# A change to a kernel

A Trainium2 kernel in raw Bass. Each change is traced through the code before it is run; then its result is given, and at the end why.

## The inputs

From the reference program:

~~~python
kernel_name = 'mk_gnn_resnorm_d4_gnn_r32_f1d2d3'
~~~

The reference program's inputs, by name, type and shape:

~~~text
x: float32 [3125, 64]
src: int32 [100000]
dst: int32 [100000]
edge_type_32: int32 [100000]
L0_gnn_W1a: float32 [64, 128]
L0_gnn_b1a: float32 [128]
L0_gnn_W1b: float32 [128, 128]
L0_gnn_b1b: float32 [128]
L0_gnn_W2a: float32 [128, 128]
L0_gnn_b2a: float32 [128]
L0_gnn_W2b: float32 [128, 64]
L0_gnn_b2b: float32 [64]
L1_gnn_relation_emb: float32 [32, 64]
L1_gnn_W: float32 [128, 64]
L2_gnn_W: float32 [64, 64]
L2_gnn_att_src: float32 [64]
L2_gnn_att_dst: float32 [64]
L2_gnn_bias: float32 [64]
L2_gnn_W_ih: float32 [192, 64]
L2_gnn_W_hh: float32 [192, 64]
L2_gnn_b_ih: float32 [192]
L2_gnn_b_hh: float32 [192]
L3_gnn_W0: float32 [3, 64, 128]
L3_gnn_b0: float32 [128]
L3_gnn_W1: float32 [3, 128, 128]
L3_gnn_b1: float32 [128]
L3_gnn_W2: float32 [3, 128, 128]
L3_gnn_b2: float32 [128]
L3_gnn_W3: float32 [3, 128, 64]
L3_gnn_b3: float32 [64]
L3_gnn_ln_g: float32 [3, 128]
L3_gnn_ln_b: float32 [3, 128]
~~~

## The kernel

This version passes the check below. Parts that the changes do not touch are left out, as marked.

~~~python
import numpy as np
from contextlib import ExitStack
import concourse.bass as bass
from concourse import mybir
F32, F16, BF16 = mybir.dt.float32, mybir.dt.float16, mybir.dt.bfloat16
I32 = mybir.dt.int32
ALU = mybir.AluOpType
ACT = mybir.ActivationFunctionType
AXX = mybir.AxisListType.X
P = 128
N, D, E, NREL = 3125, 64, 100000, 32
NB = -(-N // P)
NPAD = NB * P
NT = -(-E // P)
TG = 4
NG = -(-NT // TG)
TP = NG * TG
RB = -(-NT // P)
LAST = E - (NT - 1) * P
# ... lines 20 to 25 stand in the diff
BSTEPS = NG + NB - 1
LO = 2048.0
BIG = 1.0e30
EPS = 1e-5
SLOPE = 0.2
HELD = 6
# ... lines 32 to 35 left out
CW = 4
CHUNKS = -(-NB // CW)
PEN = 5
G3W = 3 * D
class Signal:
    def __init__(self, sem, step):
        self.sem, self.step, self.base = sem, step, 0
    def at(self, i=0):
        return self.base + (i + 1) * self.step
    def close(self, n):
        self.base += n * self.step
class Order:
    def __init__(self, eng, sem):
        self.eng, self.sem, self.n = eng, sem, 0
# ... lines 50 to 55 left out
class Kit:
    def __init__(self, nc, ctx):
        self.nc, self.ctx = nc, ctx
        self.pe, self.dve, self.act, self.pool, self.sp = nc.tensor, nc.vector, nc.scalar, nc.gpsimd, nc.sync
        self.known = {}
        self.V = Order(self.dve, ctx.enter_context(nc.semaphore("vector_order")))
        self.A = Order(self.act, ctx.enter_context(nc.semaphore("scalar_order")))
        self.G = Order(self.pool, ctx.enter_context(nc.semaphore("gpsimd_order")))
        self.stages = [(e, Order(e, ctx.enter_context(nc.semaphore(n + "_stage"))))
                       for e, n in ((self.pe, "tensor"), (self.dve, "vector"), (self.act, "scalar"), (self.pool, "gpsimd"))]
    def sig(self, name, step=1):
        if name not in self.known:
            self.known[name] = Signal(self.ctx.enter_context(self.nc.semaphore(name)), step)
        return self.known[name]
    def meet(self, names):
        engines = [{"pe": self.pe, "dve": self.dve, "act": self.act, "pool": self.pool, "sp": self.sp}[n] for n in names.split()]
        ends = [(o.sem, o.mark(e.drain())) for e, o in self.stages if e in engines]
        for e in engines:
            for sem, n in ends:
                e.wait_ge(sem, n)
class Names:
    pass
def carver(arena, start=0):
    at = [start]
    def carve(name, shape, dt):
        size = int(np.prod(shape[1:])) * mybir.dt.size(dt) // 2
        size += size % 2
        flat = arena[0:shape[0], at[0]:at[0] + size]
        at[0] += size
        flat = flat if dt == F16 else flat.bitcast(dt)
        axes = "abcd"[:len(shape) - 1]
        if len(shape) == 2:
            return flat
        return flat.rearrange(f"p ({' '.join(axes)}) -> p {' '.join(axes)}", **dict(zip(axes, shape[1:])))
    carve.at = lambda: at[0]
    return carve
def load_row(k, eng, row, least, most):
    return k.nc.values_load_multi_w_load_instructions(
        row, engines=[eng.engine], min_val=least, max_val=most,
        skip_runtime_bounds_check_because="the walk's steps stay in range by how they are counted")[1]
def constants(k, sb, first, cst):
    iota_i = first("iota_i", [P, 512], I32)
    pcol_i = first("pcol_i", [P, 1], I32)
    cst.iota = sb("iota", [P, 256], F32)
    cst.pcol = sb("pcol", [P, 1], F32)
    cst.iota16 = sb("iota16", [P, NB * WIN], F16)
    cst.ident = sb("ident", [P, P], F32)
    cst.ident16 = sb("ident16", [P, P], F16)
    cst.ones = sb("ones", [P, P], F32)
    iota_made = k.sig("iota_made")
    def on_pool(pool):
        pool.iota(iota_i[:, :], pattern=[[1, 512]], base=0, channel_multiplier=0)
        pool.iota(pcol_i[:, :], pattern=[[0, 1]], base=0, channel_multiplier=1).then_inc(iota_made.sem, 1)
    def on_dve(dve):
        dve.wait_ge(iota_made.sem, 1)
# ... lines 111 to 118 left out
    k.meet("pe dve act pool sp")
def rank_edges(k, sb, cst, psum, dram, arena, S):
    names = (("src", NPAD), ("dst", NPAD), ("edge_type_32", 0))
# ... lines 122 to 150 stand in the diff
        for m, (name, _) in enumerate(names):
            r = raw[name]
            sp.wait_ge(pad_set.sem, pad_set.at(m))
# ... lines 154 to 166 stand in the diff
            dve.wait_ge(edges_in.sem, edges_in.at(8))
            if m:
                dve.wait_ge(cols_turned.sem, cols_turned.at(m * RB - 1))
            dve.tensor_copy(rows_f[:, :, :], raw[name][:, :, :]).then_inc(cols_cast.sem, 1)
            if m == 0:
                dve.wait_ge(cols_copied.sem, cols_copied.at(RB - 1))
                V(dve.tensor_copy(col_i[:, 0, :], src_f[:, :]))
                V(dve.tensor_scalar(col_i[:, 1, :], col_i[:, 0, :], 7, None, ALU.logical_shift_right))
                dve.tensor_copy(src_a[:, :], col_i[:, 1, :])
                V(dve.tensor_copy(src_a16[:, :], col_i[:, 1, :]))
# ... lines 177 to 183 stand in the diff
                dve.wait_ge(tile_counts.sem, tile_counts.at(it))
                if it:
                    dve.wait_ge(scanned.sem, scanned.at(it - 1))
                dve.tensor_tensor_scan(flat[:, c:c + n], psum[it % 3][:, 0:n], zero[:, 0:n],
                                       flat[:, c - 1:c] if it else 0.0, ALU.add, ALU.add).then_inc(scanned.sem, 1)
            if 1 <= it <= len(wide):
                c, n = wide[it - 1]
                dve.wait_ge(scanned.sem, scanned.at(it - 1))
                dve.tensor_tensor(mine[:, it % 3, 0:n], flat[:, c:c + n], psum[3 + (it - 1) % 3][:, 0:n], ALU.add).then_inc(added.sem, 1)
# ... lines 193 to 210 stand in the diff
        V(dve.tensor_scalar(col_i[:, 1, :], col_i[:, 0, :], WIN - 1, None, ALU.bitwise_and))
# ... lines 212 to 218 stand in the diff
            for blk in range(RB):
                j = m * RB + blk
                if j >= 2:
                    pe.wait_ge(cols_copied.sem, cols_copied.at(j - 2))
                pe.transpose(psum[6 + j % 2][:, 0:P], rows_f[:, blk, :], cst.ident[:, :]).then_inc(cols_turned.sem, 1)
        for i, (c, n) in enumerate(wide):
            pe.wait_ge(one_made.sem, one_made.at((c + n - 1) // TP))
            if i >= 3:
                pe.wait_ge(scanned.sem, scanned.at(i - 3))
                pe.wait_ge(added.sem, added.at(i - 3))
            pe.matmul(psum[i % 3][:, 0:n], ones16[:, :], flat_hot[:, c:c + n], start=True, stop=True)
            pe.matmul(psum[3 + i % 3][:, 0:n], later[:, :], flat_hot[:, c:c + n], start=True, stop=True).then_inc(tile_counts.sem, 1)
    def on_act(act):
        for m in range(3):
            for blk in range(RB):
                j = m * RB + blk
# ... lines 235 to 250 stand in the diff
    on_act(k.act)
# ... lines 252 to 267 stand in the diff
    V = k.V
    def on_dve(dve):
        dve.tensor_tensor(c_row[0:1, 1:ng], first[0:1, tg:TP:tg], cst.iota16[0:1, 1:ng], ALU.add)
        dve.memset(c_row[0:1, 0:1], 0.0).then_inc(row_made.sem, 1)
        for blk in range(blocks):
# ... lines 273 to 275 left out
        for blk in range(blocks):
            V(dve.tensor_scalar(le[:, :], c_all[:, :], step[:, blk:blk + 1], None, ALU.is_le))
            V(dve.tensor_reduce(count[:, blk:blk + 1], le[:, :], axis=AXX, op=ALU.add))
        dve.drain().then_inc(counted.sem, 1)
        dve.wait_ge(turned.sem, turned.at())
        dve.tensor_scalar(count_t[:, :], psum[0][0:blocks, 0:P], -1.0, None, ALU.add).then_inc(copied.sem, 1)
        dve.wait_ge(moved.sem, moved.at(blocks - 1))
        for blk in range(blocks):
            ins = dve.tensor_tensor(j_row[0:1, blk * P:(blk + 1) * P], cst.iota[0:1, 0:P], g_row[0:1, blk * P:(blk + 1) * P], ALU.subtract)
# ... lines 285 to 291 stand in the diff
        pe.wait_ge(counted.sem, counted.at())
        pe.transpose(psum[0][0:blocks, 0:P], count[:, :], cst.ident[:, :]).then_inc(turned.sem, 1)
    def on_sp(sp):
        sp.wait_ge(copied.sem, copied.at())
        for blk in range(blocks):
            sp.dma_start(g_row[0:1, blk * P:(blk + 1) * P], count_t[blk:blk + 1, :]).then_inc(moved.sem, 16)
# ... lines 298 to 304 left out
def load_nodes(k, x, src, arena):
    padded, nodes_in = k.sig("nodes_padded"), k.sig("nodes_in", 16)
    cut = NB * NPAD * 5 // 8
    def on_dve(dve):
        dve.memset(x[:, NB - 1, :], 0.0).then_inc(padded.sem, 1)
        dve.wait_ge(nodes_in.sem, nodes_in.at(1))
        dve.memset(arena[:, 0:cut], 0.0)
    def on_sp(sp):
        sp.wait_ge(padded.sem, padded.at())
        sp.dma_start(x[:, 0:NB - 1, :], src[0:(NB - 1) * P].rearrange("(a b) d -> b a d", b=P)).then_inc(nodes_in.sem, 16)
        sp.dma_start(x[0:N - (NB - 1) * P, NB - 1, :], src[(NB - 1) * P:N]).then_inc(nodes_in.sem, 16)
    def on_act(act):
        act.wait_ge(nodes_in.sem, nodes_in.at(1))
        act.memzero(arena[:, cut:])
    on_dve(k.dve)
    on_sp(k.sp)
# ... lines 321 to 392 stand in the diff
        ins = pe.matmul(bank[:, 0:w], A[:, a, J * P:(J + 1) * P], parts[:, a, :], start=(a == 0),
                        stop=(a == NB - 1 and itself is None))
    if itself is not None:
        ins = pe.matmul(bank[:, 0:w], itself, parts[:, J, :], start=False, stop=True)
# ... lines 397 to 399 left out
    V = k.V
# ... lines 401 to 410 left out
def layer_norm(k, x, out, work, stat, f, eps=EPS):
    dve, act, V = k.dve, k.act, k.V
    nb = x.shape[1]
    mean, var = stat[:, 0, 0:nb], stat[:, 1, 0:nb]
    wide = lambda s: s.unsqueeze(2).to_broadcast([P, nb, f])
    centred, squared, ready = k.sig("norm_centred"), k.sig("norm_squared"), k.sig("root_in")
    V(dve.tensor_reduce(mean, x, axis=AXX, op=ALU.add))
# ... lines 418 to 422 left out
    V(dve.tensor_reduce(var, work, axis=AXX, op=ALU.add))
# ... lines 424 to 429 left out
    for it in range(n + max(lags)):
# ... lines 431 to 499 left out
def layer_gin(k, sb, cst, psum, dram, A, x):
    w1a, w1b = sb("w1a", [D, P], F32), sb("w1b", [P, P], F32)
    w2a, w2b = sb("w2a", [P, P], F32), sb("w2b", [P, D], F32)
    bias = sb("gin_bias", [P, 2], F32)
# ... lines 504 to 562 left out
    for s in (high, rest_made, lows):
        s.close(NB)
    k.meet("dve act pe sp")
# ... lines 566 to 592 stand in the diff
    own = carve("own_scores", [P, NB, NREL], F32)
    ht = carve("ht", [D, 2, P], F32)
    filled, turned, copied = k.sig("table_filled"), k.sig("nodes_turned"), k.sig("nodes_copied")
    made, evac, out = k.sig("nodes_made"), k.sig("table_evac"), k.sig("table_out", 16)
    parted, lessened = k.sig("table_parted"), k.sig("table_lessened")
    def on_pe(pe):
        for stage, i in lagged(NB, (0, 1)):
            if stage == 0:
                if i >= 2:
                    pe.wait_ge(copied.sem, copied.at(i - 2))
                pe.transpose(psum[i % 2][0:D, 0:P], h_in[:, i, :], cst.ident[:, :]).then_inc(turned.sem, 1)
            else:
                pe.wait_ge(copied.sem, copied.at(i))
                if i >= 4:
                    pe.wait_ge(filled.sem, filled.at(i - 4))
                pe.matmul(psum[2 + i % 4][:, 0:2 * NREL], ht[:, i % 2, :], scores_w, start=True, stop=True).then_inc(made.sem, 1)
# ... lines 609 to 635 left out
        sp.dma_start(dram["table"].rearrange("(a b) c -> b a c", b=P), rows).then_inc(out.sem, 16)
# ... lines 637 to 658 left out
    pairs, lane = carve("lane_pairs", [P, 2, 2, P], F32), carve("lane", [P, 2, P], F32)
    now, fade = carve("largest_now", [P, 4], F32), carve("fade", [P, 4], F32)
    tiles = [min(TG, NT - g * TG) for g in range(NG)]
    tails = [k.sig(f"tails{r}", 16) for r in range(8)]
    step_cols, hot_made, turned, own_made = k.sig("step_columns"), k.sig("own_hot"), k.sig("own_turned"), k.sig("own_copied")
# ... lines 664 to 666 left out
    kept, gaps, weighed, summed, added, counts = k.sig("most_kept"), k.sig("sum_gap"), k.sig("sum_weights"), k.sig("block_summed"), k.sig("block_added"), k.sig("degree_added")
    landed = lambda g: tails[g % 8].at(sum(tiles[g % 8:g + 1:8]) - 1)
    row = lambda t, at: t[:, bass.ds(at, 1), :].rearrange("p o c -> p (o c)")
    scores, lookups, lanes, rows, sums = psum[0:2], psum[2:4], psum[4], psum[5], psum[6:8]
    def on_pool(pool):
        for g in range(NG):
            if g >= 8:
                pool.wait_ge(tails[g % 8].sem, landed(g - 8))
            if g >= RG:
                pool.wait_ge(summed.sem, summed.at(g - RG + NB - 1))
            for t in range(tiles[g]):
                j = g * TG + t
                pool.indirect_dma_start(ring[:, j % (RG * TG), :], None, dram["table"],
                                        bass.IndirectOffsetOnAxis(ap=S.dst_i[:, j:j + 1], axis=0)).then_inc(tails[g % 8].sem, 16)
    def on_pe(pe):
        at_j, at_r = {}, {}
# ... lines 683 to 726 left out
        at_g, at_j, at_h = {}, {}, {}
# ... lines 728 to 769 left out
        at_j, at_a = {}, {}
# ... lines 771 to 864 left out
def attention_hop(k, arena, start, cst, psum, dram, S, scores_w, x, ent, h_in, hop):
# ... lines 866 to 868 left out
    at = carve.at()
# ... lines 870 to 874 left out
    dve, V = k.dve, k.V
    part, square = acc[:, :, 0:D], carver(arena, rest)("squares", [P, NB, D], F32)
# ... lines 877 to 895 left out
def layer_attention(k, cst, psum, dram, arena, x, S, keep):
    dve, pe, act, sp = k.dve, k.pe, k.act, k.sp
    region = (HELD * NPAD)
    spilled, restored = k.sig("adjacency_spilled", 16), k.sig("adjacency_restored", 16)
# ... lines 900 to 907 stand in the diff
    S.step_typ = keep("step_typ", [P, BSTEPS, TG], BF16)
    S.step_count = keep("step_count", [P, BSTEPS], F32)
    scores_w = keep("scores_w", [D, 2 * NREL], F32)
    first = carver(arena, region)
# ... lines 912 to 914 left out
    cst.minus_block = keep("minus_block", [P, NB], F32)
    cst.iota_st = keep("iota_st", [P, P, TG], BF16)
    cst.iota_rel = keep("iota_rel", [P, TG, NREL], BF16)
    cst.ident_b = keep("ident_b", [P, P], BF16)
    relation_in, turned, copied, made = k.sig("weights_in", 16), k.sig("nodes_turned"), k.sig("nodes_copied"), k.sig("nodes_made")
# ... lines 920 to 942 left out
        V = k.V
# ... lines 944 to 963 left out
    room = lambda st: (lambda name, shape, dt: st.enter_context(k.nc.sbuf_tensor(name, shape, dt)))
# ... lines 965 to 971 left out
def gat_attention(k, sb, cst, psum, dram, A, x, gat):
# ... lines 973 to 976 left out
    far = sb("gat_far", [P, 1], F32)
    restored = k.sig("adjacency_restored", 16)
    V = k.V
# ... lines 980 to 983 left out
        turned, copied, made, kept = k.sig("nodes_turned"), k.sig("nodes_copied"), k.sig("nodes_made"), k.sig("gat_kept")
# ... lines 985 to 1025 left out
    with ExitStack() as st:
        pen = st.enter_context(k.nc.sbuf_tensor("gat_penalty", [P, PEN, CW * P], F32))
        low = st.enter_context(k.nc.sbuf_tensor("gat_low", [P, 2, CW * P], F32))
# ... lines 1029 to 1072 left out
    rows = sb("gat_rows", [P, 2, 2, CW * P], F32)
# ... lines 1074 to 1079 left out
    steps = [(c, a) for c in range(CHUNKS) for a in range(NB)]
# ... lines 1081 to 1163 left out
    bias = sb("gat_bias", [P, D], F32)
# ... lines 1165 to 1171 left out
    V = k.V
# ... lines 1173 to 1175 left out
    turned, copied, made = k.sig("nodes_turned"), k.sig("nodes_copied"), k.sig("nodes_made")
# ... lines 1177 to 1243 left out
        part = gate[:, :, 0:D]
# ... lines 1245 to 1260 left out
    dve, pe, act, sp, V = k.dve, k.pe, k.act, k.sp, k.V
# ... lines 1262 to 1268 left out
    whole = [carver(r)("whole", [P, NB, P], F32) for r in part_room]
    cst.dinv = [root[:, i, :] for i in range(5)]
# ... lines 1271 to 1298 left out
    wide = w_now[:, :, 0:D]
# ... lines 1300 to 1313 left out
    ins = None
# ... lines 1315 to 1324 left out
    V = k.V
    w_in, gain_in, w_made = k.sig("weights_in", 16), k.sig("cheb_gain_in", 16), k.sig("cheb_w_made")
    summed, taken, h_turned, turned = k.sig("block_gathered"), k.sig("cheb_taken"), k.sig("nodes_turned"), k.sig("cheb_turned")
    copied, scaled_made, high, rest, low = k.sig("nodes_copied"), k.sig("cheb_scaled"), k.sig("split_high"), k.sig("split_rest"), k.sig("split_low")
# ... lines 1329 to 1342 left out
    wide = lambda c, n, m=P: c.unsqueeze(2).to_broadcast([P, n, m])
# ... lines 1344 to 1554 left out
    def on_pool(pool):
        def shift(q):
            layer, hop, c = turns[q]
            f, n = CHEB_CHUNKS[c]
            v, i = y[:, f:f + n, :], half(layer, c)
            if c == 0:
                pool.wait_ge(gain_in.sem, gain_in.at(2 * layer + 1))
            pool.wait_ge(normed.sem, normed.at(i))
            k.G(pool.tensor_tensor(v, v, along(gain[:, 0, :], n), ALU.mult))
            pool.tensor_tensor(v, v, along(gain[:, 1, :], n), ALU.add).then_inc(shifted.sem, 1)
        def scale(q):
            layer, hop, c = turns[q]
            f, n = CHEB_CHUNKS[c]
            i, work = half(layer, c), work_of(c, n)
            if layer < LAYERS - 1:
                pool.wait_ge(y_made.sem, y_made.at(i))
                pool.tensor_tensor(work, y[:, f:f + n, :], wide(cst.dinv[0][:, f:f + n], n), ALU.mult).then_inc(y_scaled.sem, 1)
                pool.wait_ge(y_high.sem, y_high.at(i))
                pool.tensor_tensor(work, work, broad[0][:, f:f + n, 0:P], ALU.subtract).then_inc(y_rest.sem, 1)
        for q, (layer, hop, c) in enumerate(turns):
            if hop:
                if c:
                    scale(q - 1)
                shift(q)
                if c == NC - 1:
                    scale(q)
# ... lines 1581 to 1595 left out
def cheb_last(k, rings, cst, psum, A, y, parts, w_now, b_all):
# ... lines 1597 to 1602 left out
    V = k.V
    weights, w_made = k.sig("weights_in", 16), k.sig("cheb_w_made")
    turned, copied, made, outs = k.sig("nodes_turned"), k.sig("nodes_copied"), k.sig("nodes_made"), k.sig("block_out")
# ... lines 1606 to 1681 left out
    def on_dve(dve):
        for q, (hop, c) in enumerate(turns):
            f, n = CHEB_CHUNKS[c]
            wide = lambda m: cst.dinv[m][:, f:f + n].unsqueeze(2).to_broadcast([P, n, D])
            both = psum[2][:, 0:n * P].rearrange("p (n c) -> p n c", n=n)
            now = t[:, 0:n, :]
# ... lines 1688 to 1718 left out
def store(k, x, out):
    done = k.sig("result_out", 16)
    k.sp.dma_start(out[0:(NB - 1) * P].rearrange("(a b) d -> b a d", b=P), x[:, 0:NB - 1, :]).then_inc(done.sem, 16)
    k.sp.dma_start(out[(NB - 1) * P:N], x[0:N - (NB - 1) * P, NB - 1, :]).then_inc(done.sem, 16)
    k.sp.wait_ge(done.sem, done.at(1))
def build(nc, dram, out):
    with ExitStack() as ctx:
        k = Kit(nc, ctx)
        cst, S = Names(), Names()
        def room(stack):
            return lambda name, shape, dt: stack.enter_context(nc.sbuf_tensor(name, shape, dt))
        sb = room(ctx)
        psum = [ctx.enter_context(nc.psum_tensor(f"bank{i}", [P, 512], F32)) for i in range(8)]
        arena = sb("adjacency", [P, NB * NPAD], F16)
        A = arena[:, :].rearrange("b (a n) -> b a n", a=NB)
        x_room = sb("x_nodes", [P, NB * D * 2], F16)
        x = carver(x_room)("x", [P, NB, D], F32)
        cst.stat = sb("stat", [P, 4, NB], F32)
        S.degree = sb("degree", [P, NB], F32)
# ... lines 1738 to 1757 stand in the diff
                layer_gin(k, room(st), cst, psum, dram, A, x)
        with ExitStack() as st:
# ... lines 1760 to 1765 left out
        store(k, x, out)
def scratch(nc, dram):
# ... lines 1768 to 1774 stand in the diff
          "L2_gnn_W", "L2_gnn_att_src", "L2_gnn_att_dst", "L2_gnn_bias", "L2_gnn_W_ih", "L2_gnn_W_hh", "L2_gnn_b_ih",
          "L2_gnn_b_hh",
# ... lines 1777 to 1784 left out
    arrays, dram = {}, {}
# ... lines 1786 to 1788 left out
        dram[name] = nc.dram_tensor("in_" + name, a.shape, _mybir.dt.from_np(a.dtype), kind="ExternalInput").ap()
# ... lines 1790 to 1794 left out
~~~

## The check

Each version is built for the chip and then run in the instruction-level simulator with its race detector on. The run must end, and the outputs must be finite and agree with the reference within bounds. A version can fail by a data race, a semaphore race, a deadlock, NaN or inf, wrong values, a read of memory that it has not written, or a refusal by the build. The simulator fills memory that was never written with NaN and refuses most reads of bytes that still belong to an earlier tile.

## Change 1, to the kernel above

~~~diff
--- before.py
+++ after.py
@@ -20,6 +20,8 @@
 WIN = 16
 NWIN = NPAD // WIN
 TGA = 2
+SLOTS = 5
+MAGIC = 12582912.0
 AHEAD = 8
 NGA = -(-NT // TGA)
 ASTEPS = NGA + NWIN - 1
@@ -122,29 +124,30 @@
     first = carver(arena)
     raw = {name: first("raw_" + name, [P, RB, P], I32) for name, _ in names}
     rows_f = first("rows_f", [P, RB, P], F32)
-    pad_pair = first("pad_pair", [P, 2], I32)
     col_i = first("col_i", [P, 2, TP], I32)
     cols = [first(f"col_{m}", [P, TP], F32) for m in range(3)]
     src_f, dst_f, typ_f = cols
     src_a = first("src_a", [P, TP], F32)
+    src_b = first("src_b", [P, TP], F32)
     src_a16 = first("src_a16", [P, TP], F16)
     ones16 = first("ones16", [P, P], F16)
     later = first("later", [P, P], F16)
     one_a = first("one_a", [P, NB, TP], F16)
-    counted = first("counted", [P, NB, TP], F32)
+    counted = first("counted", [P, 4 + NB * TP], F32)
     mine = sb("mine", [P, 3, 512], F32)
-    zero = sb("zeros", [P, 512], F32)
-    pos_f = sb("pos_f", [P, TP], F32)
-    pos_i, lo_i, hi_i = [sb(n, [P, TP], I32) for n in ("pos_i", "lo_i", "hi_i")]
+    starts = sb("group_starts", [P, NB * NG], F16)
+    whole = sb("start_tile", [P, 2, 512 // TG], F32)
+    zero = first("zeros", [P, 512], F32)
+    over_raw = carver(arena)
+    pos_f, place_f, tile_f = [over_raw(n, [P, TP], F32) for n in ("pos_f", "place_f", "tile_f")]
     flat_hot = one_a.rearrange("p a k -> p (a k)")
-    flat = counted.rearrange("p a k -> p (a k)")
+    flat = counted[:, 4:4 + NB * TP]
     wide = [(c, min(512, NB * TP - c)) for c in range(0, NB * TP, 512)]
-    quarter = TP // 4
     pad_set, edges_in = k.sig("pad_set"), k.sig("edges_in", 16)
-    pads_made, pads_out = k.sig("pads_made"), k.sig("pads_out", 16)
     cols_cast, cols_turned, cols_copied = k.sig("cols_cast"), k.sig("edges_turned"), k.sig("edges_copied")
-    one_made, tile_counts, scanned, added, placed = k.sig("one_made"), k.sig("tile_counts"), k.sig("scanned"), k.sig("mine_added"), k.sig("placed")
-    S.scattered = k.sig("sorted_out", 16)
+    one_made, tile_counts, scanned, added = k.sig("one_made"), k.sig("tile_counts"), k.sig("scanned"), k.sig("mine_added")
+    cleared, kept = k.sig("count_cleared"), k.sig("starts_kept")
+    starts_out, starts_in = k.sig("starts_out", 16), k.sig("starts_in", 16)
     def on_sp(sp):
         full = (RB - 1) * P
         rest = NT - 1 - full
@@ -154,13 +157,20 @@
             sp.dma_start(r[:, 0:RB - 1, :], dram[name][0:full * P].rearrange("(b q c) -> q b c", q=P, c=P)).then_inc(edges_in.sem, 16)
             sp.dma_start(r[0:rest, RB - 1, :], dram[name][full * P:(NT - 1) * P].rearrange("(q c) -> q c", c=P)).then_inc(edges_in.sem, 16)
             sp.dma_start(r[rest:rest + 1, RB - 1, 0:LAST], dram[name][(NT - 1) * P:E].rearrange("(q c) -> q c", q=1)).then_inc(edges_in.sem, 16)
-        sp.wait_ge(pads_made.sem, pads_made.at())
-        sp.dma_start(dram["sorted"].rearrange("(q k) c -> q k c", q=P)[LAST:P, NT - 1, :], pad_pair[LAST:P, :]).then_inc(pads_out.sem, 16)
+        sp.wait_ge(kept.sem, kept.at(len(wide) - 1))
+        sp.dma_start(dram["starts"].rearrange("(o a) g -> o (a g)", o=1), starts[0:1, :]).then_inc(starts_out.sem, 16)
+        sp.wait_ge(starts_out.sem, starts_out.at())
+        for slot in range(SLOTS):
+            sp.dma_start(S.tile_raw[slot:NB * SLOTS:SLOTS, :], dram["starts"]).then_inc(starts_in.sem, 16)
+    def floor_of_fifth(dve, out, x):
+        V = k.V
+        V(dve.tensor_scalar(out, x, 1.0 / SLOTS, -0.4, ALU.mult, ALU.add))
+        V(dve.tensor_scalar(out, out, MAGIC, None, ALU.add))
+        V(dve.tensor_scalar(out, out, -MAGIC, None, ALU.add))
     def on_dve(dve):
         V = k.V
-        dve.memset(pad_pair[:, 0:1], NPAD)
-        dve.memset(pad_pair[:, 1:2], 0).then_inc(pads_made.sem, 1)
         dve.memset(zero[:, :], 0.0)
+        dve.memset(counted[:, 0:4], 0.0).then_inc(cleared.sem, 1)
         dve.memset(ones16[:, :], 1.0)
         dve.tensor_scalar(later[:, :], cst.iota[:, 0:P], cst.pcol[:, :], -1.0, ALU.is_le, ALU.mult)
         for m, (name, _) in enumerate(names):
@@ -177,7 +187,8 @@
                 for a in range(NB):
                     dve.tensor_scalar(one_a[:, a, :], src_a16[:, :], float(a), None, ALU.is_equal).then_inc(one_made.sem, 1)
                 V(dve.tensor_scalar(col_i[:, 1, :], col_i[:, 0, :], 127, None, ALU.bitwise_and))
-                V(dve.tensor_copy(S.src_b[:, :], col_i[:, 1, :]))
+                dve.tensor_copy(src_b[:, :], col_i[:, 1, :])
+                V(dve.tensor_copy(S.src_b16[:, :], col_i[:, 1, :]))
         for it in range(len(wide) + 2):
             if it < len(wide):
                 c, n = wide[it]
@@ -193,18 +204,22 @@
             if it >= 2:
                 c, n = wide[it - 2]
                 dve.wait_ge(added.sem, added.at(it - 2))
+                dve.wait_ge(kept.sem, kept.at(min(it - 1, len(wide) - 1)))
                 last = k.V.mark(dve.tensor_tensor(flat[:, c:c + n], mine[:, (it - 1) % 3, 0:n], flat_hot[:, c:c + n], ALU.mult))
         dve.wait_ge(V.sem, last)
+        V(dve.tensor_reduce(pos_f[:, :], flat.rearrange("p (a k) -> p k a", a=NB), axis=AXX, op=ALU.add))
+        V(dve.tensor_copy(col_i[:, 0, :], pos_f[:, :]))
+        V(dve.tensor_scalar(col_i[:, 1, :], col_i[:, 0, :], P - 1, None, ALU.bitwise_and))
+        V(dve.tensor_copy(S.lane_of[:, :], col_i[:, 1, :]))
+        V(dve.tensor_scalar(col_i[:, 1, :], col_i[:, 0, :], 7, None, ALU.logical_shift_right))
+        V(dve.tensor_copy(tile_f[:, :], col_i[:, 1, :]))
+        floor_of_fifth(dve, place_f[:, :], tile_f[:, :])
+        V(dve.scalar_tensor_tensor(place_f[:, :], place_f[:, :], -float(SLOTS), tile_f[:, :], ALU.mult, ALU.add))
+        V(dve.scalar_tensor_tensor(S.row_of[:, :], src_a[:, :], float(SLOTS), place_f[:, :], ALU.mult, ALU.add))
         dve.wait_ge(cols_copied.sem, cols_copied.at(3 * RB - 1))
-        dve.tensor_copy(S.pair[:, :, 0], src_f[:, :])
-        dve.scalar_tensor_tensor(S.pair[:, :, 1], dst_f[:, :], float(NREL), typ_f[:, :], ALU.mult, ALU.add)
-        for q in range(4):
-            part = slice(q * quarter, (q + 1) * quarter)
-            V(dve.tensor_reduce(pos_f[:, part], counted[:, :, part].rearrange("p a k -> p k a"), axis=AXX, op=ALU.add))
-            V(dve.tensor_copy(pos_i[:, part], pos_f[:, part]))
-            dve.tensor_scalar(lo_i[:, part], pos_i[:, part], P - 1, None, ALU.bitwise_and)
-            V(dve.tensor_scalar(hi_i[:, part], pos_i[:, part], 7, None, ALU.logical_shift_right))
-            dve.scalar_tensor_tensor(S.place[:, part], lo_i[:, part], float(NT), hi_i[:, part], ALU.mult, ALU.add).then_inc(placed.sem, 1)
+        dve.tensor_scalar(S.value[:, 0, :], dst_f[:, :], -float(NPAD // 2), None, ALU.add)
+        V(dve.scalar_tensor_tensor(place_f[:, :], src_b[:, :], float(NREL), typ_f[:, :], ALU.mult, ALU.add))
+        dve.tensor_scalar(S.value[:, 1, :], place_f[:, :], -LO, None, ALU.add)
         V(dve.tensor_copy(col_i[:, 0, :], dst_f[:, :]))
         V(dve.tensor_scalar(col_i[:, 1, :], col_i[:, 0, :], 4, None, ALU.logical_shift_right))
         V(dve.tensor_copy(S.win[:, :], col_i[:, 1, :]))
@@ -212,7 +227,19 @@
         V(dve.tensor_copy(S.cell[:, :], col_i[:, 1, :]))
         V(dve.scalar_tensor_tensor(S.cell[:, :], src_a[:, :], float(WIN), S.cell[:, :], ALU.mult, ALU.add))
         V(dve.scalar_tensor_tensor(S.cell[:, :], S.win[:, :], float(NB * WIN), S.cell[:, :], ALU.mult, ALU.add))
-        dve.wait_ge(pads_out.sem, pads_out.at())
+        rows = slice(0, NB * SLOTS)
+        slot, at = place_f[rows, 0:1], pos_f[rows, 0:NG]
+        near, fifth = tile_f[rows, 0:NG], place_f[rows, 4:4 + NG]
+        floor_of_fifth(dve, place_f[rows, 1:2], cst.pcol[rows, :])
+        V(dve.scalar_tensor_tensor(slot, place_f[rows, 1:2], -float(SLOTS), cst.pcol[rows, :], ALU.mult, ALU.add))
+        dve.wait_ge(starts_in.sem, starts_in.at(SLOTS - 1))
+        V(dve.tensor_copy(at, S.tile_raw[rows, :]))
+        far = float(-(-NT // SLOTS) * SLOTS)
+        V(dve.tensor_scalar(near, at, -1.0, far, ALU.mult, ALU.add))
+        V(dve.tensor_scalar(near, near, slot, None, ALU.add))
+        floor_of_fifth(dve, fifth, near)
+        V(dve.scalar_tensor_tensor(near, fifth, -float(SLOTS), near, ALU.mult, ALU.add))
+        V(dve.tensor_tensor(S.tile_of[rows, :], at, near, ALU.add))
     def on_pe(pe):
         for m in range(3):
             pe.wait_ge(cols_cast.sem, cols_cast.at(m))
@@ -235,16 +262,21 @@
                 n = min(P, TP - blk * P)
                 act.wait_ge(cols_turned.sem, cols_turned.at(j))
                 act.activation(cols[m][:, blk * P:blk * P + n], psum[6 + j % 2][:, 0:n], ACT.Copy).then_inc(cols_copied.sem, 1)
-        act.wait_ge(pads_out.sem, pads_out.at())
     def on_pool(pool):
         for name, pad in names:
             pool.memset(raw[name][:, RB - 1, :], pad).then_inc(pad_set.sem, 1)
-        for j in range(NT):
-            if j % quarter == 0:
-                pool.wait_ge(placed.sem, placed.at(j // quarter))
-            n = P if j < NT - 1 else LAST
-            pool.indirect_dma_start(dram["sorted"], bass.IndirectOffsetOnAxis(ap=S.place[0:n, j:j + 1], axis=0),
-                                    S.pair[0:n, j, :], None).then_inc(S.scattered.sem, 16)
+        pool.wait_ge(cleared.sem, cleared.at())
+        for i, (c, n) in enumerate(wide):
+            pool.wait_ge(scanned.sem, scanned.at(i))
+            now = whole[:, i % 2, 0:n // TG]
+            if i >= 2:
+                pool.wait_ge(kept.sem, kept.at(i - 2))
+            a = -(-c // TP)
+            if a * TP < c + n:
+                pool.tensor_copy(S.block_start[:, a:a + 1], counted[:, 3 + a * TP:4 + a * TP])
+            k.G(pool.tensor_scalar(now, counted[:, 3 + c:3 + c + n:TG], 1.0 / P, -127.0 / 256.0, ALU.mult, ALU.add))
+            k.G(pool.tensor_scalar(now, now, MAGIC, None, ALU.add))
+            pool.tensor_scalar(starts[:, c // TG:(c + n) // TG], now, -MAGIC, None, ALU.add).then_inc(kept.sem, 1)
     on_sp(k.sp)
     on_dve(k.dve)
     on_pe(k.pe)
@@ -252,16 +284,16 @@
     on_pool(k.pool)
     cols_turned.close(3 * RB)
     cols_copied.close(3 * RB)
-def schedule(k, sb, cst, psum, first, tg, n_steps, tag):
+def schedule(k, sb, scratch, cst, psum, first, tg, n_steps, tag):
     blocks, ng = -(-n_steps // P), TP // tg
-    c_row = sb("c_row" + tag, [1, ng], F32)
-    c_all = sb("c_all" + tag, [P, ng], F32)
-    le = sb("le" + tag, [P, ng], F32)
-    count = sb("count" + tag, [P, blocks], F32)
-    step = sb("step" + tag, [P, blocks], F32)
-    count_t = sb("count_t" + tag, [blocks, P], F32)
-    g_row = sb("g_row" + tag, [1, blocks * P], F32)
-    j_row = sb("j_row" + tag, [1, blocks * P], F32)
+    c_row = scratch("c_row" + tag, [1, ng], F32)
+    c_all = scratch("c_all" + tag, [P, ng], F32)
+    le = scratch("le" + tag, [P, ng], F32)
+    count = scratch("count" + tag, [P, blocks], F32)
+    step = scratch("step" + tag, [P, blocks], F32)
+    count_t = scratch("count_t" + tag, [blocks, P], F32)
+    g_row = scratch("g_row" + tag, [1, blocks * P], F32)
+    j_row = scratch("j_row" + tag, [1, blocks * P], F32)
     table = sb("table" + tag, [1, 2, blocks * P], I32)
     row_made, spread, counted = k.sig("walk_row_made"), k.sig("walk_spread"), k.sig("walk_counted")
     turned, copied, moved = k.sig("walk_turned"), k.sig("walk_copied"), k.sig("walk_moved", 16)
@@ -285,7 +317,7 @@
         V(ins)
         dve.tensor_scalar(table[0:1, 0, :], g_row[0:1, :], float(tg), None, ALU.mult)
         for blk in range(blocks):
-            dve.tensor_scalar(table[0:1, 1, blk * P:(blk + 1) * P], j_row[0:1, blk * P:(blk + 1) * P], float(blk * P), None, ALU.add)
+            dve.tensor_scalar(table[0:1, 1, blk * P:(blk + 1) * P], j_row[0:1, blk * P:(blk + 1) * P], float(blk * P), float(n_steps - ng), ALU.add, ALU.min)
     def on_pe(pe):
         pe.wait_ge(row_made.sem, row_made.at())
         pe.matmul(psum[0][:, 0:ng], cst.ones[0:1, :], c_row[0:1, :], start=True, stop=True).then_inc(spread.sem, 1)
@@ -321,72 +353,171 @@
     on_act(k.act)
 def build_adjacency(k, sb, cst, psum, A, S):
     A4 = A[:, :, :].rearrange("b a (j w) -> b a j w", w=WIN)
-    table = schedule(k, sb, cst, psum, S.win, TGA, ASTEPS, "_a")
-    k.meet("dve act pe")
-    RING, TURN = 3, 12
-    one_b = sb("src_hot", [P, RING, TGA, P], F16)
-    one_c = sb("cell_hot", [P, RING, TGA, NB * WIN], F16)
-    first_cell = sb("first_cell", [P, NWIN], F32)
-    halves = [(0, NB // 2), (NB // 2, NB)]
-    hot_made, hot_read = k.sig("cells_hot"), k.sig("cells_read")
+    table = S.steps
+    RING, TURN, EACH, AHEAD_R, CELLS = 3, 12, 3, 4, 6
+    ROWS, LEFT = NB * SLOTS, NT - 768
+    iota_2 = sb("iota_2", [P, NB * WIN, TGA], F16)
+    iota_4 = sb("iota_4", [P, P, TG], F16)
+    iota_t = sb("iota_t", [P, NT], F16)
+    one_b = sb("src_hot", [P, RING, P, TGA], F16)
+    one_c = sb("cell_hot", [P, RING, NB * WIN, TGA], F16)
+    cell = sb("cell_near", [P, CELLS, TGA], F16)
+    minus_first = sb("minus_first", [P, NWIN], F32)
+    over_sorted, over_base, over_win = carver(S.sorted_room), carver(S.base_room), carver(S.win_room)
+    lane_value, lane_hot = over_sorted("lane_value", [P, 2, 2, P, TG], F16), over_sorted("lane_hot", [P, 2, P, TG], F16)
+    tile_hot = over_base("tile_hot", [P, 2, NT], F16)
+    row_hot, part = over_win("row_hot", [P, 2, ROWS, TG], F16), over_win("sorted_part", [P, 2, 2 * P], F16)
+    nought = sb("nought", [P, P], F16)
+    cells_made, hot_made, hot_read = k.sig("cells_related"), k.sig("cells_hot"), k.sig("cells_read")
     done, copied = k.sig("cells_done"), k.sig("cells_copied")
-    rounds = ASTEPS // TURN * TURN
-    def dve_turn(dve, first, n):
+    group_hot, group_valued, group_read = k.sig("group_hot"), k.sig("group_valued"), k.sig("group_read")
+    part_made, part_copied, set_up, iota_made = k.sig("part_made"), k.sig("part_copied"), k.sig("sort_set_up"), k.sig("tiles_iota")
+    sort_done = k.sig("sort_done")
+    rounds = ASTEPS // TURN
+    part_v, left_v, high_v, low_v = psum[3][:, 0:2 * P], psum[4], psum[5], psum[6:8]
+    def dve_turn(dve, turn, n):
+        first = turn * TURN
         at_g = load_row(k, dve, table[0:1, 0, bass.ds(first, n)], 0, TP - TGA)
-        at_j = load_row(k, dve, table[0:1, 1, bass.ds(first, n)], 0, NWIN - 1)
         for i in range(n):
             r = i % RING
             dve.wait_ge(hot_read.sem, i + 1)
-            for t in range(TGA):
-                dve.tensor_scalar(one_b[:, r, t, :], cst.iota16[:, 0:P], S.src_b[:, bass.ds(at_g[i], TGA)][:, t:t + 1], None, ALU.is_equal)
-            for t in range(TGA):
-                ins = dve.tensor_scalar(one_c[:, r, t, :], cst.iota16[:, 0:NB * WIN], first_cell[:, bass.ds(at_j[i], 1)],
-                                        S.cell[:, bass.ds(at_g[i], TGA)][:, t:t + 1], ALU.add, ALU.is_equal)
-            ins.then_inc(hot_made.sem, 1)
+            dve.tensor_tensor(one_b[:, r], iota_2[:, 0:P, :], S.src_b16[:, bass.ds(at_g[i], TGA)].unsqueeze(1).to_broadcast([P, P, TGA]), ALU.is_equal)
+            dve.wait_ge(cells_made.sem, i + 1)
+            dve.tensor_tensor(one_c[:, r], iota_2[:, :, :], cell[:, i % CELLS, :].unsqueeze(1).to_broadcast([P, NB * WIN, TGA]),
+                              ALU.is_equal).then_inc(hot_made.sem, 1)
+            if i % EACH == EACH - 1:
+                g = i // EACH
+                at = turn * (TURN // EACH) + g
+                b = g % 2
+                dve.wait_ge(group_read.sem, g + 1)
+                dve.tensor_tensor(row_hot[:, b], iota_4[:, 0:ROWS, :], S.row_of[:, bass.ds(at * TG, TG)].unsqueeze(1).to_broadcast([P, ROWS, TG]), ALU.is_equal)
+                dve.tensor_scalar(tile_hot[0:ROWS, b, :], iota_t[0:ROWS, :], S.tile_of[0:ROWS, bass.ds(at, 1)], None, ALU.is_equal)
+                dve.tensor_tensor(lane_hot[:, b], iota_4[:, :, :], S.lane_of[:, bass.ds(at * TG, TG)].unsqueeze(1).to_broadcast([P, P, TG]),
+                                  ALU.is_equal).then_inc(group_hot.sem, 1)
         dve.sem_inc(hot_read.sem, -n)
-    def pe_turn(pe, first, n):
+        dve.sem_inc(cells_made.sem, -n)
+        if n >= EACH:
+            dve.sem_inc(group_read.sem, -(n // EACH))
+    def pe_part(pe, b, read, last=False):
+        for v in range(2):
+            lanes = part[0:ROWS, 1 - b, v * P:(v + 1) * P]
+            ins = pe.matmul(left_v[:, v * LEFT:(v + 1) * LEFT], lanes, tile_hot[0:ROWS, 1 - b, 768:NT], start=False, stop=last and v == 1)
+        ins.then_inc(part_made.sem, 1)
+        for v in range(2):
+            lanes = part[0:ROWS, 1 - b, v * P:(v + 1) * P]
+            pe.matmul(low_v[v][:, :], lanes, tile_hot[0:ROWS, 1 - b, 0:512], start=False, stop=last)
+            ins = pe.matmul(high_v[:, v * 256:(v + 1) * 256], lanes, tile_hot[0:ROWS, 1 - b, 512:768], start=False, stop=last and v == 1)
+        ins.then_inc(read.sem, 1)
+    def pe_turn(pe, turn, n):
+        first = turn * TURN
         at_j = load_row(k, pe, table[0:1, 1, bass.ds(first, n)], 0, NWIN - 1)
         for i in range(n):
             r = i % RING
             pe.wait_ge(hot_made.sem, i + 1)
-            for h, (a0, a1) in enumerate(halves):
-                for t in range(TGA):
-                    ins = pe.matmul(psum[2 * r + h][:, 0:(a1 - a0) * WIN], one_b[:, r, t, :], one_c[:, r, t, a0 * WIN:a1 * WIN],
-                                    start=(t == 0), stop=False)
+            for t in range(TGA):
+                ins = pe.matmul(psum[r][:, 0:NB * WIN], one_b[:, r, :, t], one_c[:, r, :, t], start=(t == 0), stop=False)
             ins.then_inc(hot_read.sem, 1)
-            for h, (a0, a1) in enumerate(halves):
-                pe.wait_ge(copied.sem, 2 * i + h + 1)
-                pe.matmul(psum[2 * r + h][:, 0:(a1 - a0) * WIN], cst.ident16[:, :], A4[:, a0:a1, bass.ds(at_j[i], 1), :],
-                          start=False, stop=True).then_inc(done.sem, 1)
+            pe.wait_ge(copied.sem, i + 1)
+            pe.matmul(psum[r][:, 0:NB * WIN], cst.ident16[:, :], A4[:, :, bass.ds(at_j[i], 1), :], start=False, stop=True).then_inc(done.sem, 1)
+            if i % EACH == EACH - 1:
+                g = i // EACH
+                b = g % 2
+                pe.wait_ge(group_valued.sem, g + 1)
+                pe.wait_ge(part_copied.sem, g + 1)
+                for t in range(TG):
+                    pe.matmul(part_v[0:ROWS, :], row_hot[:, b, :, t], lane_value[:, b, :, :, t], start=(t == 0), stop=(t == TG - 1))
+                pe_part(pe, b, group_read)
         pe.sem_inc(hot_made.sem, -n)
-        pe.sem_inc(copied.sem, -2 * n)
-    def act_turn(act, first, n):
+        pe.sem_inc(copied.sem, -n)
+        if n >= EACH:
+            pe.sem_inc(group_valued.sem, -(n // EACH))
+            pe.sem_inc(part_copied.sem, -(n // EACH))
+    def act_cell(act, at_g, at_j, slot):
+        act.activation(cell[:, slot, :], S.cell[:, bass.ds(at_g, TGA)], ACT.Identity, bias=minus_first[:, bass.ds(at_j, 1)]).then_inc(cells_made.sem, 1)
+    def act_turn(act, turn, n):
+        first = turn * TURN
         at_j = load_row(k, act, table[0:1, 1, bass.ds(first, n)], 0, NWIN - 1)
+        next_g = load_row(k, act, table[0:1, 0, bass.ds(first + AHEAD_R, n)], 0, TP - TGA)
+        next_j = load_row(k, act, table[0:1, 1, bass.ds(first + AHEAD_R, n)], 0, NWIN - 1)
         for i in range(n):
-            r = i % RING
-            for h, (a0, a1) in enumerate(halves):
-                act.wait_ge(done.sem, 2 * i + h + 1)
-                act.activation(A4[:, a0:a1, bass.ds(at_j[i], 1), :],
-                               psum[2 * r + h][:, 0:(a1 - a0) * WIN].rearrange("b (a o w) -> b a o w", w=WIN, o=1), ACT.Copy).then_inc(copied.sem, 1)
-        act.sem_inc(done.sem, -2 * n)
+            act.wait_ge(done.sem, i + 1)
+            act.activation(A4[:, :, bass.ds(at_j[i], 1), :], psum[i % RING][:, 0:NB * WIN].rearrange("b (a o w) -> b a o w", w=WIN, o=1),
+                           ACT.Copy).then_inc(copied.sem, 1)
+            act_cell(act, next_g[i], next_j[i], (i + AHEAD_R) % CELLS)
+            if i % EACH == EACH - 1:
+                g = i // EACH
+                act.wait_ge(part_made.sem, g + 1)
+                act.activation(part[0:ROWS, g % 2, :], part_v[0:ROWS, :], ACT.Copy).then_inc(part_copied.sem, 1)
+        act.sem_inc(done.sem, -n)
+        if n >= EACH:
+            act.sem_inc(part_made.sem, -(n // EACH))
+    def pool_turn(pool, turn, n):
+        for g in range(n // EACH):
+            b = g % 2
+            pool.wait_ge(group_hot.sem, g + 1)
+            value = S.value[:, :, bass.ds((turn * (TURN // EACH) + g) * TG, TG)].unsqueeze(2).to_broadcast([P, 2, P, TG])
+            pool.tensor_tensor(lane_value[:, b], lane_hot[:, b].unsqueeze(1).to_broadcast([P, 2, P, TG]), value, ALU.mult).then_inc(group_valued.sem, 1)
+        pool.sem_inc(group_hot.sem, -(n // EACH))
     def on_dve(dve):
-        k.V(dve.tensor_scalar(first_cell[:, :], cst.iota[:, 0:NWIN], float(NB * WIN), None, ALU.mult))
+        dve.tensor_scalar(minus_first[:, :], cst.iota16[:, 0:NWIN], -float(NB * WIN), None, ALU.mult).then_inc(iota_made.sem, 1)
+        dve.tensor_copy(iota_2[:, :, :], cst.iota16[:, :].unsqueeze(2).to_broadcast([P, NB * WIN, TGA]))
+        dve.tensor_copy(iota_4[:, :, :], cst.iota16[:, 0:P].unsqueeze(2).to_broadcast([P, P, TG]))
+        dve.tensor_copy(iota_t[:, 0:NB * WIN], cst.iota16[:, :])
+        dve.tensor_scalar(iota_t[:, NB * WIN:NT], cst.iota16[:, 0:NT - NB * WIN], float(NB * WIN), None, ALU.add)
+        dve.memset(nought[:, :], 0.0)
+        dve.memset(tile_hot[:, 1, :], 0.0)
+        dve.memset(part[:, 1, :], 0.0)
+        dve.drain().then_inc(set_up.sem, 1)
+        dve.wait_ge(set_up.sem, set_up.at())
         dve.sem_inc(hot_read.sem, RING)
-        with dve.Fori(0, rounds, TURN) as first:
-            dve_turn(dve, first, TURN)
-        dve_turn(dve, rounds, ASTEPS - rounds)
+        dve.sem_inc(group_read.sem, 1)
+        with dve.Fori(0, rounds) as turn:
+            dve_turn(dve, turn, TURN)
+        dve_turn(dve, rounds, ASTEPS - rounds * TURN)
     def on_pe(pe):
-        pe.sem_inc(copied.sem, 2)
-        with pe.Fori(0, rounds, TURN) as first:
-            pe_turn(pe, first, TURN)
-        pe_turn(pe, rounds, ASTEPS - rounds)
+        pe.sem_inc(copied.sem, 1)
+        pe.sem_inc(part_copied.sem, 1)
+        pe.wait_ge(set_up.sem, set_up.at())
+        for out, n in ((low_v[0], 512), (low_v[1], 512), (high_v, 512), (left_v, 2 * LEFT)):
+            pe.matmul(out[:, 0:n], nought[:, :], iota_t[:, 0:n], start=True, stop=False)
+        with pe.Fori(0, rounds) as turn:
+            pe_turn(pe, turn, TURN)
+        pe_turn(pe, rounds, ASTEPS - rounds * TURN)
+        pe.wait_ge(part_copied.sem, 1)
+        pe_part(pe, NG % 2, sort_done, True)
     def on_act(act):
-        with act.Fori(0, rounds, TURN) as first:
-            act_turn(act, first, TURN)
-        act_turn(act, rounds, ASTEPS - rounds)
+        act.wait_ge(iota_made.sem, iota_made.at())
+        at_g = load_row(k, act, table[0:1, 0, 0:AHEAD_R], 0, TP - TGA)
+        at_j = load_row(k, act, table[0:1, 1, 0:AHEAD_R], 0, NWIN - 1)
+        for i in range(AHEAD_R):
+            act_cell(act, at_g[i], at_j[i], i)
+        with act.Fori(0, rounds) as turn:
+            act_turn(act, turn, TURN)
+        act_turn(act, rounds, ASTEPS - rounds * TURN)
+        act.wait_ge(sort_done.sem, sort_done.at())
+        for v in range(2):
+            act.activation(S.sorted[:, v, 0:512], low_v[v][:, :], ACT.Copy)
+            act.activation(S.sorted[:, v, 512:768], high_v[:, v * 256:(v + 1) * 256], ACT.Copy)
+            act.activation(S.sorted[:, v, 768:NT], left_v[:, v * LEFT:(v + 1) * LEFT], ACT.Copy)
+    def on_pool(pool):
+        with pool.Fori(0, rounds) as turn:
+            pool_turn(pool, turn, TURN)
     on_dve(k.dve)
     on_pe(k.pe)
     on_act(k.act)
+    on_pool(k.pool)
+def block_bases(k, sb, S):
+    pool, G = k.pool, k.G
+    place, beyond = sb("place", [P, NT], F32), sb("beyond", [P, NT], F16)
+    G(pool.iota(S.base[:, :].bitcast(I32), pattern=[[P, NT]], base=0, channel_multiplier=1))
+    G(pool.tensor_copy(place[:, :], S.base[:, :].bitcast(I32)))
+    G(pool.memset(S.base[:, :], 0.0))
+    for a in range(1, NB):
+        G(pool.tensor_scalar(beyond[:, :], place[:, :], S.block_start[:, a:a + 1], None, ALU.is_ge))
+        ins = pool.tensor_tensor(S.base[:, :], S.base[:, :], beyond[:, :], ALU.add)
+        if a < NB - 1:
+            G(ins)
+    ins.then_inc(k.sig("bases_made").sem, 1)
 def block_sum(pe, A, parts, J, bank, itself=None):
     w = parts.shape[2]
     for a in range(NB):
@@ -566,27 +697,28 @@
     k.V(k.dve.tensor_tensor(res[:, :, :], res[:, :, :], b_all[:, P:P + D].unsqueeze(1).to_broadcast([P, NB, D]), ALU.add))
     layer_norm(k, res[:, :, :], x[:, :, :], scrap, cst.stat, D)
     k.meet("dve act pe sp")
-def sorted_edges(k, dram, keep, first, S):
-    sp, dve, V = k.sp, k.dve, k.V
-    pair = first("sorted_pair", [P, NT, 2], I32)
+def sorted_edges(k, cst, keep, first, S):
+    dve, V = k.dve, k.V
     S.src_f, S.typ_f = keep("sorted_src", [P, TP], F32)[:, :], keep("sorted_type", [P, TP], F32)[:, :]
     S.dst_i = keep("sorted_dst", [P, TP], I32)[:, :]
     tmp_i = first("tmp_i", [P, 2, TP], I32)
     S.first_a = first("sorted_block", [P, TP], F32)
-    pads_out, sorted_in = k.sig("pads_out", 16), k.sig("sorted_in", 16)
-    sp.wait_ge(S.scattered.sem, S.scattered.at(NT - 1))
-    sp.wait_ge(pads_out.sem, pads_out.at())
-    sp.dma_start(pair, dram["sorted"].rearrange("(q k) c -> q k c", q=P)).then_inc(sorted_in.sem, 16)
+    tmp = first("beyond_last", [P, 1], F32)
+    bases = k.sig("bases_made")
     dve.memset(S.src_f[:, NT:TP], float(NPAD))
     dve.memset(S.typ_f[:, NT:TP], 0.0)
     dve.memset(S.first_a[:, NT:TP], float(NB))
-    dve.wait_ge(sorted_in.sem, sorted_in.at())
-    dve.tensor_copy(S.src_f[:, 0:NT], pair[:, :, 0])
-    V(dve.tensor_scalar(tmp_i[:, 0, 0:NT], pair[:, :, 0], 7, None, ALU.logical_shift_right))
-    dve.tensor_copy(S.first_a[:, 0:NT], tmp_i[:, 0, 0:NT])
-    V(dve.tensor_scalar(tmp_i[:, 1, 0:NT], pair[:, :, 1], NREL - 1, None, ALU.bitwise_and))
+    dve.tensor_scalar(S.dst_i[:, 0:NT], S.sorted[:, 0, :], float(NPAD // 2), None, ALU.add)
+    V(dve.tensor_scalar(tmp_i[:, 0, 0:NT], S.sorted[:, 1, :], LO, None, ALU.add))
+    V(dve.tensor_scalar(tmp_i[:, 1, 0:NT], tmp_i[:, 0, 0:NT], NREL - 1, None, ALU.bitwise_and))
     dve.tensor_copy(S.typ_f[:, 0:NT], tmp_i[:, 1, 0:NT])
-    V(dve.tensor_scalar(S.dst_i[:, 0:NT], pair[:, :, 1], 5, None, ALU.logical_shift_right))
+    V(dve.tensor_scalar(tmp_i[:, 0, 0:NT], tmp_i[:, 0, 0:NT], 5, None, ALU.logical_shift_right))
+    V(dve.tensor_copy(S.src_f[:, 0:NT], tmp_i[:, 0, 0:NT]))
+    dve.wait_ge(bases.sem, bases.at())
+    V(dve.scalar_tensor_tensor(S.src_f[:, 0:NT], S.base[:, :], float(P), S.src_f[:, 0:NT], ALU.mult, ALU.add))
+    dve.tensor_copy(S.first_a[:, 0:NT], S.base[:, :])
+    V(dve.tensor_scalar(tmp[:, :], cst.pcol[:, :], float(LAST), float(NPAD), ALU.is_ge, ALU.mult))
+    V(dve.tensor_tensor(S.src_f[:, NT - 1:NT], S.src_f[:, NT - 1:NT], tmp[:, :], ALU.max))
 def hop_tables(k, carve, scratch_at, cst, psum, dram, scores_w, own_parts, h_in):
     rows = carve("table_rows", [P, NB, ROW], F32)
     carve = scratch_at
@@ -900,8 +1032,8 @@
     for e in (sp, dve, act, k.pool, pe):
         e.wait_ge(spilled.sem, spilled.at())
     k.meet("pe dve act pool sp")
-    sorted_edges(k, dram, keep, carver(arena, region), S)
-    S.walk = schedule(k, keep, cst, psum, S.first_a, TG, BSTEPS, "_b")
+    sorted_edges(k, cst, keep, carver(arena, region), S)
+    S.walk = schedule(k, keep, keep, cst, psum, S.first_a, TG, BSTEPS, "_b")
     S.slots = keep("walk_slots", [1, S.walk.shape[2]], I32)
     S.walk_f, S.slots_f, S.lap = [keep(n, [1, S.walk.shape[2]], F32) for n in ("walk_groups", "walk_slots_f", "walk_lap")]
     S.step_src = keep("step_src", [P, BSTEPS, TG], BF16)
@@ -1738,20 +1870,28 @@
         constants(k, sb, carver(arena), cst)
         with ExitStack() as early:
             es = room(early)
-            S.pair = es("pair", [P, TP, 2], I32)
-            S.place = es("place", [P, TP], I32)
-            early_cols = early.enter_context(ExitStack())
-            S.win, S.cell, S.src_b = [early_cols.enter_context(nc.sbuf_tensor("edge_" + n, [P, TP], F32))
-                                      for n in ("window", "cell", "src_partition")]
-            with ExitStack() as st:
-                rank_edges(k, room(st), cst, psum, dram, arena, S)
-            k.meet("dve act pe sp")
-            load_nodes(k, x, dram["x"], arena)
-            k.meet("dve act pe sp")
-            with ExitStack() as st:
-                build_adjacency(k, room(st), cst, psum, A, S)
-            k.meet("dve act pe sp")
-            early_cols.close()
+            S.sorted_room, S.base_room = es("sorted_room", [P, 4 * NT], F16), es("base_room", [P, 2 * NT], F16)
+            S.sorted = carver(S.sorted_room)("sorted_values", [P, 2, NT], F32)
+            S.base = carver(S.base_room)("sorted_base", [P, NT], F32)
+            S.block_start = es("block_start", [P, NB], F32)
+            with ExitStack() as cols:
+                cs = room(cols)
+                S.win_room = cs("window_room", [P, 2 * TP], F16)
+                S.win, S.cell = carver(S.win_room)("edge_window", [P, TP], F32), cs("edge_cell", [P, TP], F32)
+                S.src_b16, S.row_of, S.lane_of = [cs("edge_" + n, [P, TP], F16) for n in ("src_partition", "row", "lane")]
+                S.value = cs("edge_values", [P, 2, TP], F16)
+                S.tile_of, S.tile_raw = cs("tile_of", [P, NG], F32), cs("tile_raw", [P, NG], F16)
+                with ExitStack() as st:
+                    rank_edges(k, room(st), cst, psum, dram, arena, S)
+                k.meet("dve act pe sp pool")
+                S.steps = schedule(k, cs, carver(arena), cst, psum, S.win, TGA, ASTEPS, "_a")
+                k.meet("dve act pe sp pool")
+                load_nodes(k, x, dram["x"], arena)
+                k.meet("dve act pe sp pool")
+                with ExitStack() as st:
+                    build_adjacency(k, room(st), cst, psum, A, S)
+                k.meet("dve act pe sp pool")
+            block_bases(k, es, S)
             spilled = k.sig("adjacency_spilled", 16)
             k.act.dma_start(dram["adjacency"], arena[:, HELD * NPAD:]).then_inc(spilled.sem, 16)
             with ExitStack() as st:
@@ -1768,7 +1908,7 @@
     dram["table"] = nc.dram_tensor("dram_table", (NPAD, ROW), F32, kind="Internal").ap()
     dram["nodes"] = nc.dram_tensor("dram_nodes", (P, NB, D), F32, kind="Internal").ap()
     dram["adjacency"] = nc.dram_tensor("dram_adjacency", (P, (NB - HELD) * NPAD), F16, kind="Internal").ap()
-    dram["sorted"] = nc.dram_tensor("dram_sorted", (NT * P, 2), I32, kind="Internal").ap()
+    dram["starts"] = nc.dram_tensor("dram_starts", (NB, NG), F16, kind="Internal").ap()
 INPUTS = ["x", "src", "dst", "edge_type_32",
           "L0_gnn_W1a", "L0_gnn_b1a", "L0_gnn_W1b", "L0_gnn_b1b", "L0_gnn_W2a", "L0_gnn_b2a", "L0_gnn_W2b", "L0_gnn_b2b",
           "L1_gnn_relation_emb", "L1_gnn_W",
~~~

### Trace

1. The hunks, in order.
- Constants: adds `SLOTS`, `MAGIC`.
- `rank_edges` head: drops the pad pair and scatter semaphores, adds `src_b`, a 4-column lead on `counted`, `starts`, `whole`, and `over_raw` over the raw edges.
- SP: writes `starts` to DRAM and reads it five times into `S.tile_raw`.
- DVE: fills `lane_of`, `row_of`, `value`, `tile_of`.
- Pool: the scatter goes; reads of scan boundaries arrive, with `kept`.
- `schedule`: a separate `scratch` argument, in the arena for `_a`, and `min` on the window or block index.
- `build_adjacency`: one bank per cell step, plus a matmul sort in banks 3 to 7.
- `block_bases`: writes `S.base`.
- `sorted_edges`: reads `S.sorted` and `S.base` instead of DRAM.
- `build`: new rooms on `early` and `cols`. `scratch`: `dram["starts"]` replaces `sorted`.

2. Numbers: NB=25, NT=782, TP=784, NG=196, LAST=32, ASTEPS=590, ROWS=125, LEFT=14. `rounds`=49, tail 2 steps; 49*4=196 groups, equal to NG. `wide` has 39 chunks, the last of 144 columns.

3. Does the arena hold the carve? In 2-byte units: raw 5376, rows_f 1792, col_i 3136, cols 4704, src_a and src_b 3136, src_a16 784, ones16 and later 256, one_a 19600, counted 39208, zero 1024. The sum is 79016 against 80000. `over_raw` takes 4704 over the raw region, whose last reader is the DVE cast, completed before the scans. It fits.

4. Can DVE overwrite scan values that Pool has not read? Pool chunk i reads `counted[:, 3 + c:3 + c + n:TG]`, that is flat c-1 to c+n-5. DVE trip `it` overwrites chunk it-2 after `kept.at(min(it - 1, ...))`. At it=2, Pool chunks 0 and 1 are finished, including the read of flat[511]. At it=40 the wait is kept.at(38). The `block_start` copy precedes the counted Pool instruction on each core. Closed by that wait.

5. Rounding: l/128 - 127/256 lies inside ±0.497 and x/5 - 0.4 gives residues inside ±0.4, so `MAGIC` gives the floor. Group positions in one block span at most 127+511=638 < 640, so five tiles suffice. Pads have src_a=25, position 0, row 125, outside 0..124. `value` spans -1600..1600 and -2048..2047, exact in F16.

6. `S.tile_raw[slot:NB * SLOTS:SLOTS, :]` steps partitions in dim 0 only, the form the Trainium skill's DMA page leaves to dim 0. The five loads are awaited in full by `starts_in.at(SLOTS - 1)`. Only rows 0..124 are read.

7. Does the clamp `n_steps - ng` = 590-392 = 198 lose window 199? Real dst is at most 3124, window 195, so 198 and 199 hold no edge. Lookahead reaches step 593, where g=391 gives 782 = TP-TGA. Largest near cell there is 80400-79200=1200, finite in F16. For `_b`, 220-196=24 is NB-1. Closed.

8. Cell ring: ACT writes slot (i+4)%6 after done i; DVE read step i-2 from that slot before hot_made i, which precedes done i. `cells_made` starts at 4; DVE waits i+1 and subtracts n. `copied` starts at 1, so the A4 reread waits for copy i-1. Banks 0..2 are reused after copy i-3. Closed by the `copied` wait.

9. Sort pipeline: `group_read` starts at 1 and group g waits g+1, so DVE overwrites tile_hot[g%2] after `pe_part` of g-1 has read it. `part_copied` starts at 1; the PE waits g+1 before writing bank 3. ACT writes part[g%2] after part_made g+1, behind group g-1's matmuls; the Trainium skill's TensorE page states that matmuls complete in program order. At g=0 the slot 1 operands are zeros. The final `pe_part(pe, 0, ...)` reads slot 1, group 195. Each turn subtracts 4 only after a wait for 4. No cycle appears.

10. PSUM: `nought` matmuls start banks 4 to 7 over all columns used, then everything accumulates with start=False. The Trainium skill's PSUM page makes that safe, since each bank sees one clearing start. Cells use 400 columns.

11. Overlays: lane_value 2048 + lane_hot 1024 = 3072 of 3128; tile_hot 1564 of 1564; row_hot 1000 + part 512 = 1512 of 1568. ACT writes `S.sorted` after sort_done, which follows every Pool and PE reader. Closed.

12. `block_bases` runs after the meet; `G` orders its chain. `base` counts block starts not above 128*j+p, the right block. Its results are finished before `k.meet("pe dve act pool sp")` in attention.

13. Who owns `S.sorted` and `S.base` at their read? They are `es(...)` with `es = room(early)`. `layer_gin` stands inside `early`; the next `with ExitStack() as st:` is at the indentation of `with ExitStack() as early:`, so `early` has closed. `layer_attention` uses `S`, and `sorted_edges` reads `S.sorted` and `S.base` there. Formerly the data crossed this boundary in `dram["sorted"]`. The attention call is in lines left out, but no printed line within `early` makes it.

14. What lands there? `sorted_edges` first calls `keep` for src_f (3136 bytes), typ_f (3136) and dst_i (3136). If keep begins where `early` began, the old rooms are sorted at 0..6256 and base at about 6256..9384. `memset(S.src_f[:, NT:TP], ...)` hits bytes 3128..3136, the first two values of `sorted[:, 1, :]`. `dve.tensor_scalar(S.dst_i[:, 0:NT], ...)` writes 6272..9400, nearly all of base, before `S.base` is read.

15. Then `S.src_f` takes 128 times integer bits read as fp32, near 0, and `first_a` becomes about 0 for most tiles. Source blocks are lost and edge scores go to wrong nodes. All of it is on DVE after a full meet, so this is ordered overwriting, not a race; the values stay finite here. The exact allocation start in attention is not printed.

16. Weighing: ranking, schedule, cell walk and sort close. The unclosed place is the lifetime of the two sorted rooms, whose bytes are released before their consumer allocates. The forecast is finite wrong results from the attention layer, with reservation for the unseen placement of `keep`.

Verdict before the run: it gives wrong values (chance of passing: 42 in 100).

### Result

The version failed with a data race.

~~~text
RaceCondition: Single-core race (core 0)
READ(sorted_room) without proper synchronization with prior op WRITE(sorted_src) which is DVE instruction #2142, but this READ is only synchronized with DVE instructions through #2141.
Prior Instruction I-5157 : DVE Memset wait:S[gpsimd_stage]>=6 out=[dt.float32@sorted_src_set+782:[[784, 128], [1, 2]]] mode=Const constant=1162346496 
Current Instruction I-5161 : DVE TensorScalarPtr out=[dt.int32@adjacency_set+9600:[[40000, 128], [1, 782]]] in=[dt.float32@sorted_room_set+782:[[1564, 128], [1, 782]], 2048] op0=AluOpType.add reverse0=False op1=AluOpType.bypass reverse1=False apply_transpose=False is_tensor_scalar_addr=False is_scalar_tensor_tensor=False is_tensor_tensor_scan=False negate_second_output=False  update:S[vector_order]++1
~~~

## Trying a fix

Steps 13 and 14 found this. The prior memset of `sorted_src` at +782, count 2, value 3200.0, meets the current read of `sorted_room` at +782, `S.sorted[:, 1, :]`, added to 2048. Both values need a home that outlives `early`; the spilled arena tail costs no room.

~~~diff
--- before.py
+++ after.py
@@ -1897,4 +1897,12 @@
             with ExitStack() as st:
                 layer_gin(k, room(st), cst, psum, dram, A, x)
+            handed = carver(arena, NB * NPAD - 6 * NT)
+            sorted_kept, base_kept = handed("sorted_kept", [P, 2, NT], F32), handed("base_kept", [P, NT], F32)
+            k.dve.wait_ge(spilled.sem, spilled.at())
+            k.dve.wait_ge(k.sig("bases_made").sem, k.sig("bases_made").at())
+            k.dve.tensor_copy(sorted_kept, S.sorted)
+            k.dve.tensor_copy(base_kept, S.base)
+            k.meet("dve act pe sp pool")
+            S.sorted, S.base = sorted_kept, base_kept
         with ExitStack() as st:
             layer_attention(k, cst, psum, dram, arena, x, S, room(st))
~~~

The copies follow the GIN meet, the full spill count and `bases_made`, and the closing meet completes them before reuse. They occupy arena units 75308 to 80000; `sorted_edges` carves 19200 to 23906, and the restore comes later. No SBUF is added. Left-out lines before attention likely leave the tail alone. The main risk is a second fault in the sort or attention that this early stop hid. Chance of passing: 77 in 100.

The patched version passed the check.

The run confirms that moving both views out of the closing rooms clears the race, and that nothing later in the check fails; it does not test the `S.base` copy alone, and the patched version was not run on a chip. The patch cures the fault and keeps the sort on SBUF. It adds two copies and one meet, and DVE now waits for the spill inside `early`. The try guessed at left-out lines for the arena tail, and said so.

## Why change 1 failed

The deciding rule comes from the message: a write and a later read of the same bytes on DVE need a wait or an explicit drain between them, so the checker calls this overwriting a race before any output is compared. Beneath it lies the lifetime: the room of `S.sorted` closed with `early`, and `sorted_src` was given its bytes. A wait between the memset and the read would quiet the race and still leave two wrong values per partition. Before the change the sorted pairs came from `dram["sorted"]`, and `dve.wait_ge(sorted_in.sem, sorted_in.at())` stood ahead of their first read, so `sorted_edges` read no released room.

A chip would be harmed: the memset destroys two values per partition, unless the read is early enough to see the old bytes. The Trainium skill's VectorE page reports that one intervening DVE op removes staleness, and three ops stand between (not run).

The trace in hindsight. Steps 13 and 14 reached the cause and the bytes. Step 15 then dismissed the kind: "All of it is on DVE after a full meet, so this is ordered overwriting, not a race". The meet precedes the memset, so it orders nothing between the memset and the later read. The assumption was that one engine's program order is enough.

The printed code shows otherwise. `V(...)` wraps dependent DVE ops, while the memsets and the `S.dst_i` write are bare, and the add of `LO` is the first wrapped op, so no vector wait stands between. The Trainium skill's VectorE page warns that the per-op drain does not make a same-engine read after write safe.

The second loss in step 14, `S.dst_i` over most of `S.base`, depends on unconfirmed placement, and the failing run stopped before it could show. The patched version is free of it wherever `keep` begins, because both views are copied before `early` closes. Step 16 should have ranked the race first, as the checker meets it before any output is compared.

To carry over. When data moves from DRAM to views of SBUF rooms, check that the rooms outlive their last reader. Where a new tensor may reuse the bytes, its first write must come after the old view's last read; a wait that orders the write first still leaves wrong values in them. And do not count a write followed by a read of the same bytes as ordered merely because both are on one engine.
